# A change to a kernel

A Trainium2 kernel in raw Bass. Each change is traced through the code before it is run; then its result is given, and at the end why.

## The inputs

From the reference program:

~~~python
kernel_name = 'mk_perceiver_d2_seqx_r2_ca94e5'
~~~

The reference program's inputs, by name, type and shape:

~~~text
x: float32 [16, 64, 512]
ctx_1024: float32 [16, 512, 512]
mask_S2_ik0: int32 [512]
L0_xattn_qkv_w: float32 [1536, 512]
L0_xattn_proj_w: float32 [512, 512]
L0_xattn_proj_b: float32 [512]
L0_attn_Wq: float32 [512, 512]
L0_attn_bq: float32 [512]
L0_attn_Wk: float32 [512, 512]
L0_attn_bk: float32 [512]
L0_attn_Wv: float32 [512, 512]
L0_attn_bv: float32 [512]
L0_attn_Wp: float32 [32, 32]
L0_ffn_k0: bool [1024, 2048]
L0_ffn_k1: bool [2048, 2048]
L0_ffn_k2: bool [2048, 512]
L0_ffn_s0: float32 []
L0_ffn_s1: float32 []
L0_ffn_s2: float32 []
L1_xattn_Wq: float32 [512, 512]
L1_xattn_bq: float32 [512]
L1_xattn_Wk: float32 [512, 512]
L1_xattn_bk: float32 [512]
L1_xattn_Wv: float32 [512, 512]
L1_xattn_bv: float32 [512]
L1_attn_Wq: float32 [512, 1024]
L1_attn_bq: float32 [1024]
L1_attn_Wk: float32 [512, 1024]
L1_attn_bk: float32 [1024]
L1_attn_Wv: float32 [512, 1024]
L1_attn_bv: float32 [1024]
L1_attn_Wo: float32 [1024, 512]
L1_attn_bo: float32 [512]
L1_ffn_clip_x: float32 [1]
L1_ffn_clip_down: float32 [1]
L1_ffn_w_gate: float32 [1408, 512]
L1_ffn_w_up: float32 [1408, 512]
L1_ffn_w_down: float32 [512, 1408]
~~~

## The kernel

This version passes the check below. Parts that the changes do not touch are left out, as marked.

~~~python
from contextlib import ExitStack
import numpy as np
import concourse.bass as bass
from concourse import mybir
F32 = mybir.dt.float32
F32R = mybir.dt.float32r
F16 = mybir.dt.float16
BF16 = mybir.dt.bfloat16
U8 = mybir.dt.uint8
I32 = mybir.dt.int32
ALU = mybir.AluOpType
ACT = mybir.ActivationFunctionType
AX_X = mybir.AxisListType.X
P = 128
# ... lines 15 to 17 left out
TOKENS = BATCH * SEQ
TILES = TOKENS // P
# ... lines 20 to 22 left out
QMAX = 127.0
ROUND = 1.5 * 2.0 ** 23
SIGN_SHIFTS = (2.0 ** -4, 2.0 ** -5)
class Core:
# ... lines 27 to 29 left out
    def sbuf(self, stack, name, shape, dtype=F32):
        return stack.enter_context(self.nc.sbuf_tensor(name, shape, dtype))
    def psum(self, stack, name, shape, dtype=F32):
        return stack.enter_context(self.nc.psum_tensor(name, shape, dtype))
    def sem(self, stack, name):
        s = self.nc.alloc_semaphore(name)
        self.sems.append(s)
        return s
# ... lines 38 to 51 left out
class HeadWeights:
    def __init__(self, core, stack, tag, m_hi, m_lo, wqT, wk_raw, wv_raw, wk_hi, wq_hi, wk_lo, wv_lo, io, scale):
        sb = lambda n, s, d=F32: core.sbuf(stack, f"{tag}_{n}", s, d)
        sem = lambda n: core.sem(stack, f"{tag}_{n}")
        self.core, self.io, self.scale = core, io, scale
# ... lines 57 to 68 left out
        self.small_in = sem("small_in")
# ... lines 70 to 75 left out
    def load(self, sp):
        io, rows = self.io, lambda w: w.rearrange("(c p) n -> p c n", p=P)
# ... lines 78 to 130 left out
def cross_attention(core, block, tag, front, qw_sb, kw_sb, m_hi, m_lo, ctx_rows, ctx_cols, qw, kw, vw, out_bias, scale, mask=None, proj=None,
# ... lines 132 to 136 left out
    with ExitStack() as st:
        sb = lambda n, s, d=F32: core.sbuf(st, f"{tag}_{n}", s, d)
        sem = lambda n: core.sem(st, f"{tag}_{n}")
# ... lines 140 to 186 left out
        S_BANK = ET_BANK = AT_BANK = [0, 1]
# ... lines 188 to 192 left out
        small_in = sem("small_in")
# ... lines 194 to 487 left out
        def _(dve):
# ... lines 489 to 500 left out
            def split_x(n):
                for s in range(2):
                    dve.wait_ge(xhi_ok, 2 * n + s + 1)
                    at = slice(s * P, (s + 1) * P)
# ... lines 505 to 543 left out
            def turn(i, last, first=False):
# ... lines 545 to 589 left out
                if proj is not None:
                    for s in range(2):
                        dve.wait_ge(o_ok, 2 * i + s + 1)
                        rows = o_sb[s][:, :, :, :].rearrange("p k b n -> p k (b n)")
# ... lines 594 to 602 left out
                for s in range(2):
                    dve.wait_ge(y_done, 2 * i + s + 1)
                    dve.wait_ge(xb_ok, 2 * i + s + 1)
                    dve.tensor_tensor(xres[:, 2 * i + s, :], bank[Y_BANK[s]][:, :], xres[:, 2 * i + s, :], ALU.add).then_inc(x_ok, 1)
# ... lines 607 to 610 left out
        def _(pool):
            def rstd(n):
                pool.wait_ge(var_ok, 2 * n + 2)
                pool.tensor_tensor(mv[:, :, 2], mv[:, :, 1], core.eps[:, 0:1].to_broadcast([P, 2]), ALU.add).then_inc(rstd_ok, 1)
                pool.wait_ge(rstd_ok, 2 * n + 1)
                pool.tensor_tensor(mv[:, :, 3], mv[:, :, 2], core.minus_half[:, 0:1].to_broadcast([P, 2]), ALU.pow).then_inc(rstd_ok, 1)
            if biases is not None:
                pool.wait_ge(small_in, 16 * n_small)
                pool.memset(ones[:, :], 1.0).then_inc(prep, 1)
                for n, (mix, weights, by) in enumerate(((q_mix, qw_sb, bk_sb), (k_mix, kw_sb, bq_sb))):
                    for k in range(KC):
# ... lines 622 to 624 left out
                        part = term if k else mix
                        pool.tensor_scalar(part[:, :], weights[:, k, :], by[:, k:k + 1], None, ALU.mult).then_inc(mix_ok, 1)
                        if k:
                            pool.wait_ge(mix_ok, 7 * n + 2 * k)
                            pool.tensor_tensor(mix[:, :], mix[:, :], term[:, :], ALU.add).then_inc(mix_ok, 1)
                    pool.wait_ge(mix_ok, 7 * n + 7)
                pool.tensor_tensor(b_mix[:, :], bq_sb[:, :], bk_sb[:, :], ALU.mult).then_inc(mix_ok, 1)
                pool.wait_ge(mix_ok, 15)
                pool.tensor_tensor(b_sum[:, 0:2], b_mix[:, 0:2], b_mix[:, 2:4], ALU.add).then_inc(mix_ok, 1)
                pool.wait_ge(mix_ok, 16)
                pool.tensor_tensor(b_sum[:, 2:3], b_sum[:, 0:1], b_sum[:, 1:2], ALU.add).then_inc(prep, 1)
# ... lines 636 to 640 left out
            pool.wait_ge(small_in, 16 * n_small)
            rstd(1)
            def turn(i, last):
                for s in range(2):
                    pool.wait_ge(xn_ok, 2 * i + s + 1)
                    pool.tensor_tensor(xres[:, 2 * i + s, :], xres[:, 2 * i + s, :], bias_sb[:, :], ALU.add).then_inc(xb_ok, 1)
# ... lines 647 to 651 left out
class Rounding:
    def __init__(self, core, stack, io):
        nc = core.nc
        I = io["f1_wg"].shape[0]
        IC = I // P
        self.I, self.IC = I, IC
# ... lines 658 to 660 left out
        of = lambda t: [t[:, f:f + n] for f, n in zip(firsts, counts)]
        self.w_max, self.w_step, self.w_inv = of(maxima), of(steps), of(inverses)
        self.all_max, self.all_step = maxima[:, :], steps[:, :]
# ... lines 664 to 666 left out
        self.inverse_row, self.step_row = inverse, step
        by_partition = lambda v: v.rearrange("(c p) -> p c", p=P)
        self.inverse_out, self.step_out = [by_partition(v) for v in inverse], by_partition(step)
        self.gate, self.up = (internal(n, [P, KC, I], BF16) for n in ("gate_rounded", "up_rounded"))
        self.down = internal("down_rounded", [P, IC, D], BF16)
        half = I // 2
        self.matrices = []
        for rows, cols, kept in ((io["f1_wg"], io["f1_wgT"], self.gate), (io["f1_wu"], io["f1_wuT"], self.up)):
            parts = [{"width": half, "span": I, "at": slice(h * half, (h + 1) * half), "src": cols[k * P:(k + 1) * P, h * half:(h + 1) * half],
                      "dst": kept[:, k, h * half:(h + 1) * half]} for k in range(KC) for h in range(2)]
            self.matrices.append({"rows": [rows[c * P:(c + 1) * P, :] for c in range(IC)], "parts": parts})
        parts = [{"width": D, "span": D, "at": slice(0, D), "src": io["f1_wdT"][c * P:(c + 1) * P, :], "dst": self.down[:, c, :]} for c in range(IC)]
# ... lines 679 to 695 left out
def head_attention(core, block, tag, heads, front, weights, x_done, sign_weights, sign_inputs, sign_scales):
# ... lines 697 to 703 left out
    with ExitStack() as st:
        sb = lambda n, s, d=F32: core.sbuf(st, f"{tag}_{n}", s, d)
        sem = lambda n: core.sem(st, f"{tag}_{n}")
# ... lines 707 to 727 left out
        S_BANK = [[0, 1], [2, 3]]
# ... lines 729 to 767 left out
        def _(sp):
# ... lines 769 to 771 left out
            sp.dma_start(scales_in[:, :], sign_weights[4].partition_broadcast(P)).then_inc(scales_loaded, 16)
        @block.tensor
        def _(pe):
# ... lines 775 to 786 left out
            def project_transposed(banks, hi, lo, done):
                for g in range(2):
# ... lines 789 to 794 left out
                    mm.then_inc(done, 1)
# ... lines 796 to 826 left out
            def turn(i, first, last):
                if first:
                    pe.wait_ge(weights.lo_ok, 2 + KC)
# ... lines 830 to 863 left out
        def _(act):
# ... lines 865 to 876 left out
            act.wait_ge(weights.prep_dve, 3)
# ... lines 878 to 916 left out
        def _(dve):
# ... lines 918 to 924 left out
            def normalise_x(first, n):
                dve.wait_ge(rstd_ok, 2 * (FIRST + n) + 2)
                for s in range(2):
                    dve.tensor_scalar(xn[s][:, :], xres[:, first + s, :], mv[:, s, 0:1], mv[:, s, 3:4],
                                      ALU.subtract, ALU.mult).then_inc(xn_ok, 1)
            def split_x(n):
                for s in range(2):
                    dve.wait_ge(xhi_ok, 2 * (FIRST + n) + s + 1)
                    at = slice(s * P, (s + 1) * P)
                    dve.tensor_tensor(xT_lo[:, :, at], as_chunks(bank[X_BANK[s]][:, :]),
                                      xT_hi[:, :, at].bitcast(F32), ALU.subtract).then_inc(xlo_ok, 1)
# ... lines 936 to 942 left out
            def attended(i, s):
                dve.wait_ge(e_ok, 4 * i + 2 * s + 2)
                dve.reciprocal(total[s][:, :], total[s][:, :]).then_inc(rt_ok, 1)
                dve.wait_ge(rt_ok, 2 * i + s + 1)
                dve.wait_ge(av_done, 2 * i + s + 1)
                dve.tensor_tensor(att[:, :].rearrange("p (h e) -> p h e", e=HD), bank[AV_BANK[s]][:, :].rearrange("p (h e) -> p h e", e=HD),
                                  total[s][:, :].rearrange("p (h o) -> p h o", o=1).to_broadcast([P, heads, HD]),
                                  ALU.mult).then_inc(att_ok, 1)
                dve.wait_ge(att_ok, 2 * i + s + 1)
                dve.wait_ge(xb_ok, 2 * i + s + 1)
                dve.tensor_tensor(xres[:, 2 * i + s, :], att[:, :], xres[:, 2 * i + s, :], ALU.add).then_inc(x_ok, 1)
                dve.wait_ge(x_ok, 2 * i + s + 1)
            def sign_scale_steps():
                dve.wait_ge(scales_loaded, 16)
                dve.tensor_scalar(sgn[:, :], scales_in[:, 0:2], 0.0, 2.0, ALU.is_ge, ALU.mult).then_inc(sc, 1)
                dve.tensor_scalar(s_abs[:, 0:3], scales_in[:, :], -1.0, None, ALU.mult).then_inc(sc, 1)
                dve.wait_ge(sc, 2)
                dve.tensor_scalar(sgn[:, 0:1], sgn[:, 0:1], -1.0, SIGN_SHIFTS[0], ALU.add, ALU.mult).then_inc(sc, 1)
                dve.tensor_scalar(sgn[:, 1:2], sgn[:, 1:2], -1.0, SIGN_SHIFTS[1], ALU.add, ALU.mult).then_inc(sc, 1)
                dve.tensor_tensor(s_abs[:, 0:2], s_abs[:, 0:2], scales_in[:, 0:2], ALU.max).then_inc(sc, 1)
                dve.wait_ge(sc, 5)
                dve.tensor_tensor(s_abs[:, 3:4], s_abs[:, 0:1], s_abs[:, 1:2], ALU.mult).then_inc(sc, 1)
                dve.wait_ge(sc, 6)
                dve.tensor_scalar(out_scale[:, :], s_abs[:, 3:4], scales_in[:, 2:3], 4.0 * 2.0 / (SIGN_SHIFTS[0] * SIGN_SHIFTS[1]),
                                  ALU.mult, ALU.mult).then_inc(sc, 1)
                dve.wait_ge(sc, 7)
            def turn(i, first, last):
# ... lines 970 to 981 left out
                dve.tensor_tensor(expanded[:, i, :], upper[:, i, :], lower[:, i, :], ALU.subtract).then_inc(sign_ok, 1)
# ... lines 983 to 987 left out
                if not first:
                    for s in range(2):
                        at = bass.ts(2 * i + s - 2, P)
                        dve.wait_ge(fhi_ok, 2 * i + s - 1)
                        dve.tensor_tensor(fT_lo[:, :, at], as_chunks(bank[F_BANK[s]][:, :]), fT_hi[:, :, at],
                                          ALU.subtract).then_inc(flo_ok, 1)
# ... lines 994 to 1029 left out
        def _(pool):
            def rstd(n):
                pool.wait_ge(var_ok, 2 * (FIRST + n) + 2)
                pool.tensor_tensor(mv[:, :, 2], mv[:, :, 1], core.eps[:, 0:1].to_broadcast([P, 2]), ALU.add).then_inc(rstd_ok, 1)
                pool.wait_ge(rstd_ok, 2 * (FIRST + n) + 1)
                pool.tensor_tensor(mv[:, :, 3], mv[:, :, 2], core.minus_half[:, 0:1].to_broadcast([P, 2]), ALU.pow).then_inc(rstd_ok, 1)
            def normalise_signs(n, again):
                pool.wait_ge(fvar_ok, 2 * n + 2)
                pool.tensor_tensor(fmv[:, :, 2], fmv[:, :, 1], core.eps[:, 0:1].to_broadcast([P, 2]), ALU.add).then_inc(frstd_ok, 1)
# ... lines 1039 to 1041 left out
                for s in range(2):
                    if again:
                        pool.wait_ge(fT_done, 2 * n + s - 1)
                    pool.tensor_scalar(fn[s][:, :], xres[:, 2 * n + s, :], fmv[:, s, 0:1], fmv[:, s, 3:4],
                                       ALU.subtract, ALU.mult).then_inc(fn_ok, 1)
# ... lines 1047 to 1049 left out
            def turn(i, first, last, again=True):
                if not first:
                    normalise_signs(i - 1, again)
                for s in range(2):
                    pool.wait_ge(xn_ok, 2 * (FIRST + i) + s + 1)
                    pool.tensor_tensor(xres[:, 2 * i + s, :], xres[:, 2 * i + s, :], out_bias[:, :], ALU.add).then_inc(xb_ok, 1)
# ... lines 1056 to 1062 left out
def rotary_attention(core, tag, heads, wq, wk, wv, bq, bk, bv, scale, mask, rope, wo, bo, ahead):
# ... lines 1064 to 1075 left out
    with ExitStack() as st:
        sb = lambda n, s, d=F32: core.sbuf(st, f"{tag}_{n}", s, d)
        sem = lambda n: core.sem(st, f"{tag}_{n}")
# ... lines 1079 to 1116 left out
        S_BANK = [[0, 1], [2, 3]]
# ... lines 1118 to 1123 left out
        small_in = sem("small_in")
# ... lines 1125 to 1162 left out
        for name, w, hi, lo in (("k", wk, wk_hi, wk_lo), ("q", wq, wq_hi, wq_lo), ("v", wv, wv_hi, wv_lo)):
# ... lines 1164 to 1170 left out
        for n in range(NB):
            rows = slice(n * KC, (n + 1) * KC)
# ... lines 1173 to 1177 left out
        def _(sp):
            sp.dma_start(bq_col[:, :], bq).then_inc(small_in, 16)
            sp.dma_start(bv_row[:, :], bv.partition_broadcast(P)).then_inc(small_in, 16)
            sp.dma_start(tables[:, :, :], rope).then_inc(small_in, 16)
            sp.dma_start(mask_sb[:, :, :], mask).then_inc(small_in, 16)
            sp.dma_start(ident_b[:, :], core.identity_b).then_inc(small_in, 16)
            sp.dma_start(bk_col[:, :], bk).then_inc(small_in, 16)
            sp.dma_start(spread[:, :], core.spread).then_inc(small_in, 16)
            sp.dma_start(out_bias[:, :], bo.partition_broadcast(P)).then_inc(small_in, 16)
# ... lines 1187 to 1190 left out
        def _(pe):
# ... lines 1192 to 1197 left out
            def project_transposed(i, first, hi, lo, done, split):
                for g in range(GROUPS):
# ... lines 1200 to 1211 left out
                    mm.then_inc(done, 1)
# ... lines 1213 to 1220 left out
            def scores(i, s, groups):
                for g in groups:
                    at = bank[S_BANK[s][g // 2]]
# ... lines 1224 to 1273 left out
            pe.wait_ge(small_in, 16 * n_small)
# ... lines 1275 to 1301 left out
        def _(act):
# ... lines 1303 to 1307 left out
            def split_piece(n):
                src, raw, hi, _ = pieces[n]
                if src is not None:
                    act.wait_ge(w_in[n], 16)
                act.copy(hi, raw).then_inc(hi_ok, 1)
# ... lines 1313 to 1316 left out
            def turn(i, first):
                for m, (done, read, col, by) in enumerate(((k_done, k_read, bk_col, 1.0), (q_done, q_read, bq_col, scale))):
                    for g in range(GROUPS):
                        act.wait_ge(done, GROUPS * i + g + 1)
# ... lines 1321 to 1353 left out
        def _(dve):
            def layernorm(first, n):
# ... lines 1356 to 1362 left out
                for s in range(2):
                    dve.tensor_scalar(xn[s][:, :], xres[:, first + s, :], mv[:, s, 0:1], mv[:, s, 3:4],
                                      ALU.subtract, ALU.mult).then_inc(xn_ok, 1)
            def split_x(n):
                for s in range(2):
                    dve.wait_ge(xhi_ok, 2 * n + s + 1)
                    at = slice(s * P, (s + 1) * P)
                    dve.tensor_tensor(xT_lo[:, :, at], as_chunks(bank[X_BANK[s]][:, :]),
                                      xT_hi[:, :, at].bitcast(F32), ALU.subtract).then_inc(xlo_ok, 1)
            def split_piece(n):
                dve.wait_ge(hi_ok, n + 1)
                _, raw, hi, lo = pieces[n]
                dve.tensor_tensor(lo, raw, hi.bitcast(F32), ALU.subtract).then_inc(lo_ok, 1)
# ... lines 1376 to 1378 left out
            dve.wait_ge(small_in, 16 * n_small)
            dve.tensor_scalar(bq_col[:, :], bq_col[:, :], scale, None, ALU.mult).then_inc(prep_dve, 1)
# ... lines 1381 to 1385 left out
            def copy_values(i, s, banks=range(NB)):
                for n in banks:
                    dve.wait_ge(v_done, NB * (2 * i + s) + n + 1)
                    for b in range(2):
                        for a in range(2):
# ... lines 1391 to 1393 left out
                            ins = dve.tensor_tensor(dst, pairs(bank[V_BANK[s][n]][half, :]), pairs(bv_row[half, n * D:(n + 1) * D]), ALU.add)
# ... lines 1395 to 1400 left out
            def normalise(i, s):
                dve.wait_ge(e_ok, 4 * i + 2 * s + 2)
                dve.reciprocal(total[s][:, :], total[s][:, :]).then_inc(rt_ok, 1)
                dve.wait_ge(rt_ok, 2 * i + s + 1)
                dve.wait_ge(av_done, 2 * i + s + 1)
                for n in range(NB):
                    dve.tensor_tensor(att[:, n * D:(n + 1) * D].rearrange("p (h e) -> p h e", e=HD),
                                      bank[AV_BANK[n]][:, :].rearrange("p (h e) -> p h e", e=HD),
                                      total[s][:, HB * n:HB * (n + 1)].rearrange("p (h o) -> p h o", o=1).to_broadcast([P, HB, HD]),
                                      ALU.mult).then_inc(att_ok, 1)
            def split_outputs(i, s):
                for n in range(NB):
                    dve.wait_ge(aT_ok, NB * (2 * i + s) + n + 1)
                    ins = dve.tensor_tensor(aT_lo[:, 4 * n:4 * n + 4, :], as_chunks(bank[AT_BANK[s][n]][:, :]),
                                            aT_hi[:, 4 * n:4 * n + 4, :].bitcast(F32), ALU.subtract)
                ins.then_inc(alo_ok, 1)
            def add_to_x(i, s):
                dve.wait_ge(y_done, 2 * i + s + 1)
                dve.wait_ge(xb_ok, 2 * i + s + 1)
                dve.tensor_tensor(xres[:, 2 * i + s, :], bank[s][:, :], xres[:, 2 * i + s, :], ALU.add).then_inc(x_ok, 1)
            def turn(i, first):
# ... lines 1422 to 1424 left out
                def spread_keys(s, g):
                    if 4 * s + g >= 2:
                        dve.wait_ge(s_done, 8 * i + 4 * s + g - 1)
                    for a in range(AB):
                        ins = dve.tensor_tensor(
                            k_diag[g % 2][:, a, :, :].rearrange("p b (j n) -> p b j n", j=4),
                            kT[:, g, a, s * P:(s + 1) * P].rearrange("p (b o n) -> p b o n", o=1, n=SEQ).to_broadcast([P, 2, 4, SEQ]),
                            spread[:, :].rearrange("p (b j o) -> p b j o", b=1, o=1).to_broadcast([P, 2, 4, SEQ]), ALU.mult)
                    ins.then_inc(kd_ok, 1)
                for n in range(2 * GROUPS):
# ... lines 1435 to 1442 left out
                    for t in range(2):
                        ins = dve.tensor_tensor(flat(prods[t]), flat(pair[:, :, :]), table(t), ALU.mult)
# ... lines 1445 to 1474 left out
            with dve.Fori(1, TURNS) as i:
# ... lines 1476 to 1479 left out
        def _(pool):
            def rstd(n):
                pool.wait_ge(var_ok, 2 * n + 2)
                pool.tensor_tensor(mv[:, :, 2], mv[:, :, 1], core.eps[:, 0:1].to_broadcast([P, 2]), ALU.add).then_inc(rstd_ok, 1)
# ... lines 1484 to 1487 left out
            pool.wait_ge(small_in, 16 * n_small)
            with pool.Fori(0, TURNS) as i:
                for s in range(2):
                    pool.wait_ge(xn_ok, 2 * i + s + 1)
                    pool.tensor_tensor(xres[:, 2 * i + s, :], xres[:, 2 * i + s, :], out_bias[:, :], ALU.add).then_inc(xb_ok, 1)
                for n in range(2 * GROUPS):
                    dst = (kT if n < GROUPS else qT)[:, n % GROUPS, :, :]
                    pool.wait_ge(prod_ok, 8 * i + n + 1)
                    pool.tensor_tensor(dst[:, 0, :], prods[0][:, 0, :], prods[1][:, 1, :], ALU.subtract)
                    pool.tensor_tensor(dst[:, 1, :], prods[1][:, 0, :], prods[0][:, 1, :], ALU.add).then_inc(rope_ok, 1)
                rstd(i + 1)
def sign_mlp(core, block, tag, w0_sb, bits, xT_hi, xT_lo, w1, w2, sgn, out_scale, bits_read, finished, rounding):
    nc = core.nc
    xres, ident = core.xres, core.ident
    H = w1.shape[0] * P
    HC = H // P
    HALVES = 2
# ... lines 1505 to 1510 stand in the diff
        w1_sb = sb("w1", [P, HC, HC, P], BF16)
        w2_sb = sb("w2", [P, HC, D], BF16)
        raw = [bits[:, n, :] for n in range(RAW)]
        a_hi = sb("a_hi", [P, HC, HT], F16)
        a_lo = sb("a_lo", [P, HC, HT], F16)
        with ExitStack() as early:
            xn = [core.sbuf(early, f"{tag}_xn{s}", [P, D]) for s in range(2)]
        b_hi = sb("b_hi", [P, HC, HT], F16)
        b_lo = sb("b_lo", [P, HC, HT], F16)
        act32 = [sb(f"act{n}", [P, HT]) for n in range(2)]
# ... lines 1521 to 1534 left out
        h_read = sem("hidden_read")
        hhi_ok = sem("hidden_hi_ok")
        hlo_ok = sem("hidden_lo_ok")
        y_done = sem("y_done")
        y_read = sem("y_read")
        W2_RAW = HC * D // H
        maxima_raw, raw_part, rounded_out, inv_row = rounding.maxima_raw, rounding.raw_part, rounding.rounded_out, rounding.inv_row
        w_max, w_step, w_inv, matrices = rounding.w_max, rounding.w_step, rounding.w_inv, rounding.matrices
# ... lines 1543 to 1549 stand in the diff
        rounded_ok = sem("rounded_ok")
        part_out = [sem(f"part_out{n}") for n in range(2)]
        rows = [(m, c) for m in range(3) for c in range(len(matrices[m]["rows"]))]
        parts = [(m, a) for m in range(3) for a in range(len(matrices[m]["parts"]))]
        @block.sync
        def _(sp):
            sp.wait_ge(bits_read, KC)
            for n in range(HC):
                if n >= RAW:
                    sp.wait_ge(w1_ok, n - RAW + 1)
                sp.dma_start(raw[n % RAW], w1[n, :, :]).then_inc(raw_in[n % RAW], 16)
            for n in range(W2_RAW):
                sp.wait_ge(w1_ok, HC - RAW + n + 1)
                sp.dma_start(raw[n], w2[:, n * H:(n + 1) * H]).then_inc(raw_in[n], 16)
            sp.wait_ge(w2_ok, W2_RAW)
            for n, (m, c) in enumerate(rows):
# ... lines 1566 to 1584 stand in the diff
                if n:
                    last = matrices[parts[n - 1][0]]["parts"][parts[n - 1][1]]
                    sp.wait_ge(rounded_ok, 2 * n)
                    sp.dma_start(last["dst"], rounded_out[(n - 1) % 2][:, 0:last["width"]]).then_inc(part_out[(n - 1) % 2], 16)
            last = matrices[parts[-1][0]]["parts"][parts[-1][1]]
            sp.wait_ge(rounded_ok, 2 * len(parts))
            sp.dma_start(last["dst"], rounded_out[(len(parts) - 1) % 2][:, 0:last["width"]]).then_inc(part_out[(len(parts) - 1) % 2], 16)
            sp.wait_ge(part_out[0], 16 * ((len(parts) + 1) // 2))
            sp.wait_ge(part_out[1], 16 * (len(parts) // 2))
        @block.tensor
        def _(pe):
            def await_part(n, k, made):
                ok, count = (hhi_ok, made) if n == 0 else (hlo_ok, made + 2)
                if k == 0:
                    pe.wait_ge(ok, count - 2)
                elif k == HC - 2:
                    pe.wait_ge(ok, count)
            def hidden(first, k_chunks, weights, hi, lo, cols):
                with pe.Fori(0, HC // 2) as i:
                    for s in range(2):
                        pe.wait_ge(h_read, first + 2 * i + s + 1)
                        if first == HC:
                            pe.wait_ge(w1_ok, 2 * i + s + 1)
                        for n, part in enumerate((hi, lo)):
                            for k in range(k_chunks):
                                if k_chunks == HC:
                                    await_part(n, k, first)
                                mm = pe.matmul(h_bank[s][:, :], weights(2 * i + s, k), part[:, k, cols],
# ... lines 1613 to 1620 left out
            for half in range(HALVES):
# ... lines 1622 to 1624 left out
                hidden(2 * half * HC, KC, lambda f, k: w0_sb[:, k, bass.ts(f, P)], xT_hi, xT_lo, slice(half * HT, (half + 1) * HT))
                if half == 0:
                    transpose_last()
                hidden((2 * half + 1) * HC, HC, lambda f, k: w1_sb[:, f, k, :], a_hi, a_lo, slice(0, HT))
                if half == 0:
                    pe.wait_ge(w2_ok, W2_RAW)
                for t in range(HT // P):
                    pe.wait_ge(y_read, half * (HT // P) + t + 1)
                    for n, part in enumerate((b_hi, b_lo)):
                        for k in range(HC):
                            if t == 0:
                                await_part(n, k, (2 * half + 2) * HC)
                            mm = pe.matmul(y_bank[t % 2][:, :], part[:, k, t * P:(t + 1) * P], w2_sb[:, k, :],
                                           start=(n == 0 and k == 0), stop=(n == 1 and k == HC - 1))
                    mm.then_inc(y_done, 1)
        @block.scalar
        def _(act):
            act.preload_act_table(ACT.Relu)
            for layer in range(2 * HALVES):
                if layer == 1:
# ... lines 1645 to 1648 left out
                with act.Fori(0, HC // 2) as i:
                    for s in range(2):
                        act.wait_ge(h_done, layer * HC + 2 * i + s + 1)
                        act.wait_ge(hlo_ok, layer * HC + 2 * i + s + 1)
                        act.activation(act32[s][:, :], h_bank[s][:, :], ACT.Relu, scale=sgn[:, layer % 2:layer % 2 + 1]).then_inc(h_read, 1)
        @block.vector
        def _(dve):
# ... lines 1656 to 1658 left out
            for s in range(2):
                dve.tensor_scalar(xn[s][:, :], xres[:, TILES - 2 + s, :], mv[:, s, 0:1], rstd[:, s:s + 1],
                                  ALU.subtract, ALU.mult).then_inc(xn_ok, 1)
            def split_last():
                for s in range(2):
                    dve.wait_ge(xhi_ok, s + 1)
                    at = slice((TILES - 2 + s) * P, (TILES - 1 + s) * P)
                    dve.tensor_tensor(xT_lo[:, :, at], x_bank[s][:, :].rearrange("p (k n) -> p k n", k=KC), xT_hi[:, :, at],
                                      ALU.subtract).then_inc(xlo_ok, 1)
            def row_maxima(which):
                for n in which:
                    m, c = rows[n]
# ... lines 1671 to 1702 stand in the diff
            pool.memset(core.spare[:, 1:2], 0.0).then_inc(h_read, 2)
            pool.memset(core.spare[:, 2:3], 0.0).then_inc(y_read, 2)
            pool.memset(core.spare[:, 3:4], 0.0).then_inc(hlo_ok, 2)
            pool.wait_ge(var_ok, 2)
            pool.tensor_tensor(var[:, :], mv[:, :, 1], core.eps[:, 0:1].to_broadcast([P, 2]), ALU.add).then_inc(rstd_ok, 1)
            pool.wait_ge(rstd_ok, 1)
            pool.tensor_tensor(rstd[:, :], var[:, :], core.minus_half[:, 0:1].to_broadcast([P, 2]), ALU.pow).then_inc(rstd_ok, 1)
            for f in range(HC):
                if f < 4:
                    pool.wait_ge(h_done, 4 * f + 3)
                else:
                    pool.wait_ge(h_done, HC + f - 3)
                pool.wait_ge(raw_in[f % RAW], 16 * (f // RAW + 1))
                pool.tensor_scalar(w1_sb[:, f, :, :], raw[f % RAW].rearrange("p (k f) -> p k f", k=HC), 2.0, -1.0,
                                   ALU.mult, ALU.add).then_inc(w1_ok, 1)
            nc.clear_and_free_semaphores(finished)
            for n in range(W2_RAW):
                pool.wait_ge(raw_in[n], 16 * (HC // RAW + 1))
# ... lines 1721 to 1740 stand in the diff
    xres, ident = core.xres, core.ident
    I, IC = weights.I, weights.IC
    HALVES, HT = 2, TOKENS // 2
    with ExitStack() as st:
        sb = lambda n, s, d=F32: core.sbuf(st, f"{tag}_{n}", s, d)
        sem = lambda n: core.sem(st, f"{tag}_{n}")
# ... lines 1747 to 1754 left out
        d_row = sb("d_row", [P, D])
        xT_q = sb("xT_q", [P, KC, TOKENS], BF16)
        silu = [sb(f"silu{n}", [P, HT]) for n in range(HALVES)]
# ... lines 1758 to 1767 left out
        a_step = sb("a_step", [P, 2])
        a_inv = sb("a_inv", [P, 2])
        h_max = sb("h_max", [P, HALVES * IC])
        x_bank, g_bank, u_bank = core.bank[2:4], core.bank[4:6], core.bank[6:8]
        x_banks = core.bank[0:4]
        gate_in = sem("gate_in")
# ... lines 1774 to 1779 stand in the diff
        xn_ok = sem("xn_ok")
        xT_done = sem("xT_done")
        xT_ok = sem("xT_ok")
        clip_ok = sem("clip_ok")
        amax_ok = sem("amax_ok")
        all_ok = sem("all_ok")
# ... lines 1786 to 1798 left out
        y_ok = sem("y_ok")
        sum_ok = sem("sum_ok")
        stored = sem("stored")
        block = st.enter_context(nc.Block())
        @block.sync
        def _(sp):
# ... lines 1805 to 1811 stand in the diff
                sp.wait_ge(sum_ok, t + 1)
                sp.dma_start(out_v[t, :, :], xres[:, t, :]).then_inc(stored, 16)
            sp.wait_ge(stored, 16 * TILES)
        @block.tensor
        def _(pe):
            def gate_and_up(i):
                for s in range(HALVES):
# ... lines 1819 to 1821 left out
                    for w, bank, arrived in ((gT, g_bank, gate_in), (uT, u_bank, up_in)):
                        if i == 0:
                            pe.wait_ge(arrived, 16)
                        for k in range(KC):
                            mm = pe.matmul(bank[s][:, :], w[:, k, i * P:(i + 1) * P],
                                           xT_q[:, k, s * HT:(s + 1) * HT], start=(k == 0), stop=(k == KC - 1))
# ... lines 1828 to 1838 left out
            for t in range(TILES):
                pe.wait_ge(hq_ok, t + 1)
                pe.wait_ge(y_ok, t + 1)
                for k in range(IC):
                    mm = pe.matmul(x_bank[t % 2][:, :], inner_q[:, k, t * P:(t + 1) * P], dT[:, k, :],
                                   start=(k == 0), stop=(k == IC - 1))
# ... lines 1845 to 1851 stand in the diff
                act.wait_ge(xT_done, t + 1)
                act.copy(xT[:, :, t * P:(t + 1) * P], x_banks[t % 4][:, :].rearrange("p (k n) -> p k n", k=KC)).then_inc(xT_ok, 1)
            act.wait_ge(set_ok, 3)
            act.wait_ge(astep_ok, 2)
            act.wait_ge(xT_ok, TILES)
            for s in range(HALVES):
                at = slice(s * HT, (s + 1) * HT)
                act.activation(xT[:, :, at], xT[:, :, at], ACT.Identity, bias=plus_round[:, 0:1], scale=a_inv[:, 0:1]).then_inc(xr_a, 1)
# ... lines 1860 to 1865 left out
            for t in range(TILES):
                at = slice(t * P, (t + 1) * P)
                act.activation(inner[:, :, at], inner[:, :, at], ACT.Identity, bias=plus_round[:, 0:1], scale=a_inv[:, 1:2]).then_inc(hr_a, 1)
        @block.vector
        def _(dve):
# ... lines 1871 to 1875 left out
            dve.tensor_scalar(var[:, :], mv[:, :, 1], LN_EPS, None, ALU.add)
            dve.memset(expo[:, :], -0.5).then_inc(var_ok, 1)
            dve.memset(plus_round[:, :], ROUND).then_inc(set_ok, 1)
# ... lines 1879 to 1881 left out
            for t in range(TILES):
                dve.tensor_scalar(xn[:, t, :], xres[:, t, :], mv[:, t, 0:1], rstd[:, t:t + 1], ALU.subtract, ALU.mult).then_inc(xn_ok, 1)
# ... lines 1884 to 1887 left out
            def activation_step(n):
                dve.wait_ge(clip_ok, 1)
                dve.wait_ge(all_ok, n + 1)
                dve.scalar_tensor_tensor(a_step[:, n:n + 1], clip_s[:, n:n + 1], 1.0 / QMAX, a_all[:, n:n + 1], ALU.mult, ALU.mult).then_inc(astep_ok, 1)
                dve.wait_ge(astep_ok, 2 * n + 1)
                dve.reciprocal(a_inv[:, n:n + 1], a_step[:, n:n + 1]).then_inc(astep_ok, 1)
                dve.wait_ge(astep_ok, 2 * n + 2)
            activation_step(0)
            for m in range(2):
                dve.tensor_scalar(steps[m][:, :], weights.w_step[m], a_step[:, 0:1], None, ALU.mult).then_inc(steps_ok, 1)
            for s in range(HALVES):
                at = slice(s * HT, (s + 1) * HT)
                dve.wait_ge(xr_a, s + 1)
                dve.tensor_scalar(xT_q[:, :, at], xT[:, :, at], ROUND - QMAX - 1.0, ROUND, ALU.max, ALU.subtract).then_inc(xr_b, 1)
                dve.wait_ge(xr_b, s + 1)
                dve.tensor_scalar(xT_q[:, :, at], xT_q[:, :, at], QMAX, None, ALU.min).then_inc(xq_ok, 1)
            dve.wait_ge(steps_ok, 2)
            for i in range(IC):
                for s in range(HALVES):
                    dve.wait_ge(silu_ok, 2 * i + s + 1)
                    dve.scalar_tensor_tensor(inner[:, i, s * HT:(s + 1) * HT], u_bank[s][:, :], steps[1][:, i:i + 1], silu[s][:, :],
                                             ALU.mult, ALU.mult).then_inc(h_ok, 1)
                for s in range(HALVES):
                    dve.wait_ge(h_ok, 2 * i + s + 3)
                    dve.tensor_reduce(h_max[:, 2 * i + s:2 * i + s + 1], inner[:, i, s * HT:(s + 1) * HT], AX_X, ALU.max,
                                      apply_absolute_value=True).then_inc(hmax_ok, 1)
            dve.wait_ge(hmax_ok, HALVES * IC)
            dve.tensor_reduce(a_max[:, 1:2], h_max[:, :], AX_X, ALU.max).then_inc(amax_ok, 1)
            activation_step(1)
            def scale_outputs(t):
                dve.wait_ge(y_done, t + 1)
# ... lines 1919 to 1925 stand in the diff
                dve.tensor_scalar(inner_q[:, :, at], inner[:, :, at], ROUND - QMAX - 1.0, ROUND, ALU.max, ALU.subtract).then_inc(hr_b, 1)
                dve.wait_ge(hr_b, t + 1)
                dve.tensor_scalar(inner_q[:, :, at], inner_q[:, :, at], QMAX, None, ALU.min).then_inc(hq_ok, 1)
                if t >= 2:
                    scale_outputs(t - 2)
            for t in range(TILES - 2, TILES):
                scale_outputs(t)
        @block.gpsimd
        def _(pool):
# ... lines 1935 to 1941 left out
            def add_outputs(t):
                pool.wait_ge(y_ok, t + 3)
                pool.tensor_tensor(xres[:, t, :], xres[:, t, :], y32[t % 2][:, :], ALU.add).then_inc(sum_ok, 1)
            for t in range(TILES):
                add_outputs(t)
def program(nc, io):
    with ExitStack() as stack:
        core = Core(nc)
        core.xres = core.sbuf(stack, "xres", [P, TILES, D])
        core.ident = core.sbuf(stack, "ident", [P, P])
        core.minus_half = core.sbuf(stack, "minus_half", [P, 1])
        core.eps = core.sbuf(stack, "eps", [P, 1])
        core.stats = core.sbuf(stack, "stats", [P, TILES, 6])
        core.spare = core.sbuf(stack, "spare", [P, 8])
        core.bank = [core.psum(stack, f"bank{n}", [P, D]) for n in range(8)]
        core.identity_b = io["identity_b"]
        core.spread = io["spread"]
        rows = lambda w: w.rearrange("(c p) n -> p c n", p=P)
        rounding = Rounding(core, stack, io)
        sign_stack = ExitStack()
        phases = ExitStack()
        with ExitStack() as queries_weights:
# ... lines 1964 to 1972 left out
            weights = HeadWeights(core, queries_weights, "s0", m_hi, m_lo, wqT, wk_raw, wv_raw, wk_hi, wq_hi, wk_lo, wv_lo, io, 32 ** -0.5)
# ... lines 1974 to 1977 left out
            x_done = cross_attention(core, block, "x0", front, qw, kw, m_hi, m_lo, io["ctx_rows"], io["ctx_cols"],
                                     io["x0_qw"], io["x0_kw"], io["x0_vw"], io["x0_pb"], (D // 8) ** -0.5, mask=io["mask"],
                                     proj=io["x0_pw"], x=io["x"], identity=io["identity"], following=weights, spare_weights=spare_weights,
# ... lines 1981 to 1987 left out
            sgn, out_scale, scales_in = (sign_stack.enter_context(nc.sbuf_tensor(f"f0_{n}", [P, width], F32, side="right"))
                                         for n, width in (("sgn", 2), ("out_scale", 1), ("scales_in", 3)))
            lower = queries_weights.enter_context(nc.sbuf_tensor("f0_lower_bits", [P, KC, hidden], U8, side="right"))
            bits_read = head_attention(core, block, "s0", 16, front, weights, x_done, (io["f0_w0"], upper, lower, w0, io["f0_scales"]),
                                       sign_inputs, (scales_in, sgn, out_scale))
        finished, core.sems = core.sems, []
        freed = sign_mlp(core, block, "f0", w0, upper, *sign_inputs, io["f0_w1"], io["f0_w2"], sgn, out_scale, bits_read, finished, rounding)
# ... lines 1995 to 1997 left out
        with ExitStack() as st:
# ... lines 1999 to 2007 left out
            cross_attention(core, block, "x1", front, qw, kw, m_hi, m_lo, io["ctx_rows"], io["ctx_cols"], io["x1_qw"], io["x1_kw"],
                            io["x1_vw"], io["x1_vb"], float(1.0 / np.sqrt(D).astype(np.float32)), biases=(io["x1_qb"], io["x1_kb"]),
                            clip=100.0, ahead=[(rows(io[f"s1_w{n}"]), on_chip[n][:, :, :]) for n in "kq"], context=context, outputs=outputs, freed=freed)
# ... lines 2011 to 2015 left out
        quantized_ffn(core, "f1", rounding, io["f1_clips"], io["out"])
# ... lines 2017 to 2061 left out
    half = 32
# ... lines 2063 to 2067 left out
def kernel(**inputs):
# ... lines 2069 to 2072 left out
    io = {n: nc.dram_tensor(f"in_{n}_dram", a.shape, mybir.dt.from_np(a.dtype), kind="ExternalInput").ap() for n, a in arrays.items()}
    io["out"] = nc.dram_tensor(OUT, (TOKENS, D), F32, kind="ExternalOutput").ap()
# ... lines 2075 to 2077 left out
~~~

## The check

Each version is built for the chip and then run in the instruction-level simulator with its race detector on. The run must end, and the outputs must be finite and agree with the reference within bounds. A version can fail by a data race, a semaphore race, a deadlock, NaN or inf, wrong values, a read of memory that it has not written, or a refusal by the build. The simulator fills memory that was never written with NaN and refuses most reads of bytes that still belong to an earlier tile.

## Change 1, to the kernel above

~~~diff
--- before.py
+++ after.py
@@ -1505,6 +1505,8 @@
     HT = TOKENS // HALVES
     RAW = KC
     HALF_ROWS = rounding.IC
+    ROW_TURNS = (0, 8, 15, 22, 22)
+    PART_TURNS = ((), (0, 1), (2, 3), (4, 5), (6, 7), (), (8, 9), (10, 11), (12, 13), (14, 15), (16,), (17, 18), (19, 20), (21, 22), (23, 24), (25, 26))
     with ExitStack() as st:
         sb = lambda n, s, d=F32: core.sbuf(st, f"{tag}_{n}", s, d)
         sem = lambda n: core.sem(st, f"{tag}_{n}")
@@ -1543,7 +1545,7 @@
         row_in = [sem(f"row_in{n}") for n in range(RAW)]
         wmax_ok = sem("weight_max_ok")
         wstep_ok = sem("weight_step_ok")
-        inv_out = sem("inverse_out")
+        inv_out = [sem(f"inverse_out{m}") for m in range(3)]
         inv_in = sem("inverse_in")
         part_in = [sem(f"part_in{n}") for n in range(2)]
         scaled_ok = sem("scaled_ok")
@@ -1566,19 +1568,27 @@
                 slot = n % RAW if m < 2 else 0
                 if n >= RAW:
                     sp.wait_ge(wmax_ok, n - RAW + 1 if m < 2 else n)
+                if n == 2 * HALF_ROWS:
+                    sp.wait_ge(wstep_ok, 3)
+                    for q in range(2):
+                        sp.dma_start(rounding.inverse_out[q], w_inv[q], allow_slow_non_contiguous=True).then_inc(inv_out[q], 16)
                 sp.dma_start(maxima_raw[m][slot], matrices[m]["rows"][c]).then_inc(row_in[slot], 16)
-            sp.wait_ge(wstep_ok, 4)
-            for m in range(3):
-                sp.dma_start(rounding.inverse_out[m], w_inv[m], allow_slow_non_contiguous=True).then_inc(inv_out, 16)
-            sp.dma_start(rounding.step_out, w_step[2], allow_slow_non_contiguous=True).then_inc(inv_out, 16)
-            sp.wait_ge(inv_out, 16 * 4)
+            sp.wait_ge(inv_out[0], 16)
+            sp.wait_ge(inv_out[1], 16)
+            sp.wait_ge(wmax_ok, len(rows))
             sp.wait_ge(h_done, 3 * HC)
             for n, (m, a) in enumerate(parts):
                 part = matrices[m]["parts"][a]
                 if a == 0:
+                    if m == 2:
+                        sp.wait_ge(inv_out[2], 32)
                     if n:
                         sp.wait_ge(scaled_ok, n)
                     sp.dma_start(inv_row[:, 0:part["span"]], rounding.inverse_row[m].partition_broadcast(P)).then_inc(inv_in, 16)
+                if n == 2:
+                    sp.wait_ge(wstep_ok, 5)
+                    sp.dma_start(rounding.inverse_out[2], w_inv[2], allow_slow_non_contiguous=True).then_inc(inv_out[2], 16)
+                    sp.dma_start(rounding.step_out, w_step[2], allow_slow_non_contiguous=True).then_inc(inv_out[2], 16)
                 if n >= 2:
                     sp.wait_ge(rounded_ok, 2 * (n - 1))
                 sp.dma_start(raw_part[n % 2][:, 0:part["width"]], part["src"]).then_inc(part_in[n % 2], 16)
@@ -1671,32 +1681,59 @@
                     slot = n % RAW if m < 2 else 0
                     dve.wait_ge(row_in[slot], 16 * (1 + sum(1 for j in range(n) if (j % RAW if rows[j][0] < 2 else 0) == slot)))
                     dve.tensor_reduce(w_max[m][:, c:c + 1], maxima_raw[m][slot], AX_X, ALU.max, apply_absolute_value=True).then_inc(wmax_ok, 1)
+            def weight_steps(first, last, which):
+                dve.wait_ge(wmax_ok, last)
+                at = slice(first, last)
+                done = 0 if first == 0 else 3
+                dve.tensor_scalar(rounding.all_step[:, at], rounding.all_max[:, at], 1.0 / QMAX, None, ALU.mult).then_inc(wstep_ok, 1)
+                dve.wait_ge(wstep_ok, done + 1)
+                for m in which:
+                    dve.reciprocal(w_inv[m], w_step[m]).then_inc(wstep_ok, 1)
+            def round_part(n):
+                m, a = parts[n]
+                width = matrices[m]["parts"][a]["width"]
+                raw_cols, out_cols = raw_part[n % 2][:, 0:width], rounded_out[n % 2][:, 0:width]
+                dve.wait_ge(inv_in, 16 * (m + 1))
+                dve.wait_ge(part_in[n % 2], 16 * (n // 2 + 1))
+                dve.tensor_tensor(raw_cols, raw_cols, inv_row[:, matrices[m]["parts"][a]["at"]], ALU.mult).then_inc(scaled_ok, 1)
+                dve.wait_ge(scaled_ok, n + 1)
+                dve.tensor_scalar(raw_cols, raw_cols, ROUND, None, ALU.add).then_inc(rounded_ok, 1)
+                dve.wait_ge(rounded_ok, 2 * n + 1)
+                if n >= 2:
+                    dve.wait_ge(part_out[n % 2], 16 * (n // 2))
+                dve.tensor_scalar(out_cols, raw_cols, ROUND, None, ALU.subtract).then_inc(rounded_ok, 1)
+            def split_hidden(first, n, s, hi, lo):
+                dve.wait_ge(h_read, first + n + 3)
+                dve.tensor_copy(hi[:, n, :], act32[s][:, :]).then_inc(hhi_ok, 1)
+                dve.wait_ge(hhi_ok, first + n + 1)
+                dve.tensor_tensor(lo[:, n, :], act32[s][:, :], hi[:, n, :], ALU.subtract).then_inc(hlo_ok, 1)
             for half in range(HALVES):
                 for layer in range(2):
                     if half == 0 and layer == 1:
                         split_last()
                     if half == 1 and layer == 1:
                         row_maxima(range(2 * HALF_ROWS, len(rows)))
-                        dve.wait_ge(wmax_ok, len(rows))
-                        dve.tensor_scalar(rounding.all_step, rounding.all_max, 1.0 / QMAX, None, ALU.mult).then_inc(wstep_ok, 1)
-                        dve.wait_ge(wstep_ok, 1)
-                        for m in range(3):
-                            dve.reciprocal(w_inv[m], w_step[m]).then_inc(wstep_ok, 1)
+                        weight_steps(2 * HALF_ROWS, len(rows), (2,))
                     hi, lo = (a_hi, a_lo) if layer == 0 else (b_hi, b_lo)
                     first = (2 * half + layer) * HC
-                    with dve.Fori(0, HC // 2) as i:
-                        for s in range(2):
-                            dve.wait_ge(h_read, first + 2 * i + s + 3)
-                            dve.tensor_copy(hi[:, 2 * i + s, :], act32[s][:, :]).then_inc(hhi_ok, 1)
-                            dve.wait_ge(hhi_ok, first + 2 * i + s + 1)
-                            dve.tensor_tensor(lo[:, 2 * i + s, :], act32[s][:, :], hi[:, 2 * i + s, :], ALU.subtract).then_inc(hlo_ok, 1)
+                    if (half, layer) == (1, 1):
+                        for n in range(HC):
+                            split_hidden(first, n, n % 2, hi, lo)
+                            for part in PART_TURNS[n]:
+                                round_part(part)
+                    else:
+                        with dve.Fori(0, HC // 2) as i:
+                            for s in range(2):
+                                split_hidden(first, 2 * i + s, s, hi, lo)
                 for t in range(HT // P):
                     dve.wait_ge(y_done, half * (HT // P) + t + 1)
                     tile = half * (HT // P) + t
                     dve.scalar_tensor_tensor(xres[:, tile, :], y_bank[t % 2][:, :], out_scale[:, 0:1], xres[:, tile, :],
                                              ALU.mult, ALU.add).then_inc(y_read, 1)
                     if half == 0:
-                        row_maxima(range(2 * HALF_ROWS * t // (HT // P), 2 * HALF_ROWS * (t + 1) // (HT // P)))
+                        row_maxima(range(ROW_TURNS[t], ROW_TURNS[t + 1]))
+                        if t == 2:
+                            weight_steps(0, 2 * HALF_ROWS, (0, 1))
             dve.wait_ge(y_read, TILES + 2)
         @block.gpsimd
         def _(pool):
@@ -1721,20 +1758,6 @@
                 k = H // D
                 pool.tensor_scalar(w2_sb[:, k * n:k * n + k, :], raw[n].rearrange("p (k f) -> p k f", k=k), 2.0, -1.0,
                                    ALU.mult, ALU.add).then_inc(w2_ok, 1)
-            for n, (m, a) in enumerate(parts):
-                part = matrices[m]["parts"][a]
-                width = part["width"]
-                pool.wait_ge(inv_in, 16 * (m + 1))
-                pool.wait_ge(part_in[n % 2], 16 * (n // 2 + 1))
-                pool.tensor_tensor(raw_part[n % 2][:, 0:width], raw_part[n % 2][:, 0:width], inv_row[:, part["at"]], ALU.mult).then_inc(scaled_ok, 1)
-                pool.wait_ge(scaled_ok, n + 1)
-                pool.tensor_scalar(raw_part[n % 2][:, 0:width], raw_part[n % 2][:, 0:width], ROUND, None, ALU.add).then_inc(rounded_ok, 1)
-                pool.wait_ge(rounded_ok, 2 * n + 1)
-                if n >= 2:
-                    pool.wait_ge(part_out[n % 2], 16 * (n // 2))
-                pool.tensor_scalar(rounded_out[n % 2][:, 0:width], raw_part[n % 2][:, 0:width], ROUND, None, ALU.subtract).then_inc(rounded_ok, 1)
-            pool.wait_ge(part_out[0], 16 * ((len(parts) + 1) // 2))
-            pool.wait_ge(part_out[1], 16 * (len(parts) // 2))
         return {"weights": (h_done, 3 * HC), "context": (h_done, 4 * HC), "rest": (y_read, TILES + 2)}
 def quantized_ffn(core, tag, weights, clips, out):
     nc = core.nc
@@ -1774,6 +1797,7 @@
         up_in = sem("up_in")
         down_in = sem("down_in")
         small_in = sem("small_in")
+        row_in = sem("row_in")
         set_ok = sem("set_ok")
         var_ok = sem("var_ok")
         rstd_ok = sem("rstd_ok")
@@ -1805,7 +1829,7 @@
             sp.dma_start(clip_in[:, :], clips.partition_broadcast(P)).then_inc(small_in, 16)
             sp.dma_start(gT[:, :, :], weights.gate).then_inc(gate_in, 16)
             sp.dma_start(uT[:, :, :], weights.up).then_inc(up_in, 16)
-            sp.dma_start(d_row[:, :], weights.step_row.partition_broadcast(P)).then_inc(small_in, 16)
+            sp.dma_start(d_row[:, :], weights.step_row.partition_broadcast(P)).then_inc(row_in, 16)
             sp.dma_start(dT[:, :, :], weights.down).then_inc(down_in, 16)
             out_v = out.rearrange("(t p) d -> t p d", p=P)
             for t in range(TILES):
@@ -1845,7 +1869,7 @@
                 mm.then_inc(y_done, 1)
         @block.scalar
         def _(act):
-            act.wait_ge(small_in, 32)
+            act.wait_ge(small_in, 16)
             act.activation(clip_s[:, :], clip_in[:, :], ACT.Sigmoid).then_inc(clip_ok, 1)
             act.preload_act_table(ACT.Silu)
             for t in range(TILES):
@@ -1919,7 +1943,7 @@
                 if t >= 2:
                     dve.wait_ge(sum_ok, t - 1)
                 dve.scalar_tensor_tensor(y32[t % 2][:, :], x_bank[t % 2][:, :], a_step[:, 1:2], d_row[:, :], ALU.mult, ALU.mult).then_inc(y_ok, 1)
-            dve.wait_ge(small_in, 32)
+            dve.wait_ge(row_in, 16)
             for t in range(TILES):
                 at = slice(t * P, (t + 1) * P)
                 dve.wait_ge(hr_a, t + 1)
~~~

### Trace

1. The hunks, in order.
 - Hunk 1 adds the tables `ROW_TURNS` and `PART_TURNS`.
 - Hunk 2 makes `inv_out` three semaphores.
 - Hunk 3 (SP) writes inverses 0 and 1 to DRAM at row 22, writes inverse 2 and the step at part 2, and changes the waits before the parts loop.
 - Hunk 4 (DVE) splits the step calculation in two with `weight_steps`, moves part rounding to DVE as `round_part`, factors out `split_hidden`, unrolls the last layer, and regroups the row maxima.
 - Hunk 5 removes rounding and its two final `part_out` waits from Pool.
 - Hunks 6 to 9 (FFN) give `d_row` its own semaphore `row_in` and lower the ACT wait to `small_in` 16.

2. Do the tables fit the lists? `PART_TURNS` has 16 entries, naming 0 to 26 once each in order. Matrices 0 and 1 give KC*2 parts each and matrix 2 gives IC. `core.bank` is `[P, D]` fp32, so D is at most 512. With D = 512 and KC = 4, 8+8+11 = 27 gives IC = 11, and `2 * HALF_ROWS` = 22 equals the last entries of `ROW_TURNS`. Five entries there suit HT//P = 4 and TILES = 8. The dimension lines are left out, but the two tables agree on IC = 11 independently. The row ranges 0-7, 8-14, 15-21 and empty cover all 22 rows once.

3. Are `wstep_ok` counts right? The first call, at half 0 and t = 2, follows `row_maxima(range(15, 22))`, waits `wmax_ok` 22, increments to 1, waits 1, then two reciprocals bring 3. The second call waits on all rows, increments to 4, waits `done + 1` = 4, and one reciprocal brings 5. SP waits 3 before DMAing `w_inv[0]` and `w_inv[1]`, and 5 before `w_inv[2]` and `w_step[2]`. All increments come from DVE, a strict FIFO, and the waits stand between step and reciprocal, which covers the same-engine read-after-write warning on the Trainium skill's VectorE page. The column split 0:22 and 22:end matches `w_max[0..1]` and `w_max[2]` if the columns run in matrix order; the lines forming `firsts` are left out.

4. Can SP stall at row 22? It waits `wmax_ok` 22 and then `wstep_ok` 3. DVE reaches both in half 0, using rows 0 to 21 that SP has already issued. The y work before it needs `w2_ok`, which SP's loop also awaited earlier. DVE next wants row 22 only in half 1 layer 1, after layer 0 of that half. SP does not need anything later than t = 2 to issue it. Rows 23 onward wait `wmax_ok` n, one at a time, as DVE reduces. No cycle.

5. Can DVE deadlock inside layer (1,1)? `round_part(0)` runs after the split of n = 1 and waits `inv_in` 16. SP issues that after `inv_out[0]`, `inv_out[1]`, every `wmax_ok`, and `h_done` 48. DVE has finished the last rows before its loop. `h_done` 48 is the last matmul of layer index 2, needing `h_read` 48, which is 46 activations plus the 2 from the memset. ACT's activation 45 needs `hlo_ok` 46, that is 44 splits plus 2. All 48 earlier splits precede this point in DVE order. Nothing in SP's parts loop waits on layer 3, so PE and ACT pausing there is harmless.

6. Parts loop, first trips. SP n = 0: loads `inv_row` and raw slot 0. n = 1: loads raw slot 1, then waits `rounded_ok` 2 and stores part 0. n = 2: passes `wstep_ok` 5, sends the two DMAs on `inv_out[2]`, waits `rounded_ok` 2, reloads slot 0, then waits `rounded_ok` 4 and stores part 1. DVE part 2 waits `part_in[0]` 32, and `part_out[0]` 16 before overwriting `rounded_out[0]`. Part 0's store has already been issued, so that arrives.

7. Middle and last trips. At n = 8 SP waits `scaled_ok` 8 before replacing `inv_row`; DVE part 7 is at turn 4 and needs nothing from n = 8. DVE part 8 waits `inv_in` 32. At n = 16 SP waits `inv_out[2]` 32 (both DMAs in full) and `scaled_ok` 16; DVE supplies it at turn 9, and part 16 waits `inv_in` 48. At the end `rounded_ok` reaches 54. The even parts give 14 stores and the odd 13, matching SP's final waits.

8. Is any part semaphore met by the wrong DMA? `part_in[n % 2]` for part n is issued after `rounded_ok` 2(n-1), so part n-2's full count was consumed. The `part_out` slot for part n is issued after its second rounding, which waited out the earlier store. `inv_in` has one load in flight. Both DMAs on `inv_out[2]` are waited for together at 32, so partial counts cannot mislead.

9. In-place arithmetic on DVE: multiply, wait `scaled_ok` n+1, add ROUND, wait `rounded_ok` 2n+1, subtract. Every dependent read has a wait. All operands are SBUF slices the Pool code used; the fp32 intermediate is stored after the ROUND add, so rounding is kept. The Trainium skill gives VectorE fp32 compute, and these two-input reads are legal there. Does a `raw_part` or `rounded_out` write hit memory still in use? Each is behind `part_in`, which SP issues only after `h_done` 48 and all `wmax_ok`, the same gate as before.

10. Was DVE's `split_hidden` altered? Wait `first + n + 3`, `act32[n % 2]`, and the increments are the old ones with n = 2i+s. At n = 0 of layer 3 it waits `h_read` 51 = 2 + 49 activations, which is right; n = 15 waits 66, the final value. The final y loop follows all 16 splits.

11. What went with Pool's removed block? Pool no longer awaits `part_out` and may enter the next phase earlier. Its printed first act there is `pool.wait_ge(small_in, 16 * n_small)`. The loader of that semaphore in `cross_attention` is left out; if it is SP, those DMAs sit behind SP's retained `part_out` waits. The place where these semaphores are later cleared is also left out. No printed line shows a collision.

12. FFN: ACT reads only `clip_in`, loaded by the first DMA, so `small_in` 16 is that DMA's full count and now its only printed increment. DVE reads `d_row` after `row_in` 16, its own load. The DRAM step was stored under `inv_out[2]`, waited at 32 by SP, well before. Three extra semaphores overall; the total cannot be formed.

13. Forecast: the printed waits order every moved access and no cycle appears. The riskiest new access is DVE's multiply by `inv_row` at part 8, closed by SP's `scaled_ok` 8 wait and DVE's `inv_in` 32. Remaining doubt lies in Pool's earlier entry to the next phase and in unseen semaphore clearing. A pass is expected.

Verdict before the run: it passes the check (chance of passing: 84 in 100).

### Result

The version passed the check. It also gave the right result on a Trainium2 chip.

## Why change 1 passed

A near version failed with a data race:

~~~text
RaceCondition: Single-core race (core 0)
WRITE(f1_part0) without proper synchronization with prior op WRITE(f1_long_row) that updates f0_row_in0 to 160, but this WRITE only waited on f0_row_in0 >= 144. Both are SDMA packets (numbered per (queue, engine) ring, over the whole run, in the order their producers registered them): prior is packets on HWDGE queue of SP (qSPDynamicHW) engines 0,1,2,3,4,5,6,7,8,9,10,11,12,13,14,15 (#108 on engine 0); current is packets on HWDGE queue of SP (qSPDynamicHW) engines 0,1,2,3,4,5,6,7,8,9,10,11,12,13,14,15 (#110 on engine 0): same ring (engine 0), but no packet from #108 up to (not including) #110 c [cut]
[cut]
~~~

From that version to this one:

~~~diff
--- before.py
+++ after.py
@@ -1576,4 +1576,5 @@
             sp.wait_ge(inv_out[0], 16)
             sp.wait_ge(inv_out[1], 16)
+            sp.wait_ge(wmax_ok, len(rows))
             sp.wait_ge(h_done, 3 * HC)
             for n, (m, a) in enumerate(parts):
~~~

The weak place is SP's first `raw_part` load. The near version's message names WRITE(f1_part0) racing with the earlier WRITE(f1_long_row), so the two very likely share bytes; their allocations are left out.

The old SP code waited `wstep_ok` 4, and DVE raised that only after waiting for all row maxima. The change moves the first two matrices' steps forward into half 0 and leaves the third's in half 1 layer 1; between the last row load and the parts the near version waits, besides `h_done`, only for `inv_out[0]` and `inv_out[1]`, whose DMAs are gated by `wstep_ok` 3, a count that covers 22 rows. `h_done` 48 does not cover the rest: it needs only 44 DVE splits, while DVE runs `row_maxima(range(2 * HALF_ROWS, len(rows)))` after 48.

The message's counts fit. Slot 0 takes rows 0, 4, 8, 12, 16 and 20, then the long rows, so `row_in[0]` reaching 160 means ten loads: four long rows, 26 rows in all. The wait for `wmax_ok` 25 before the last load proves only 144. `sp.wait_ge(wmax_ok, len(rows))` waits for 26, which DVE reaches after consuming `row_in[0]` 160, so the last load has landed and been read.

The rule is the message's and the Trainium skill's DMA page's: being on the same ring does not order writes; a completion semaphore does.

The trace in hindsight. The forecast was right. Step 9 decided it, asking whether a `raw_part` write hits memory still in use and citing "all wmax_ok". It did not identify the long-row buffer, and step 13 ranked the `inv_row` reload at part 8 as riskier. Step 9 is loose in "the same gate as before": the old SP code waited `wstep_ok` 4 and 64 on `inv_out`, and got the last row's maximum indirectly, through `wstep_ok` 4; the direct wait for all 26 is new. Step 5's "Nothing in SP's parts loop waits on layer 3" holds only for direct waits: DVE raises `scaled_ok` and `rounded_ok` between its layer 3 splits, so SP does wait on them indirectly; no cycle follows, because each of these SP waits needs only roundings of parts whose loads SP has already issued, and the splits before them, which need no later part. The recounts of 27 parts, 54, 14 and 13 stores, and 44 splits hold. The doubts in step 11 about Pool's earlier entry and the clearing, and in step 3 about column order, rested on left-out lines; the simulator pass shows no fault there, and the chip run gave the right result.

To carry over. When a wait is split so a later phase can start earlier, check what the old wait implied indirectly, here the last row load and its read, and whether the next DMA's buffer may share those bytes.
